# A change to a kernel

A Trainium2 kernel in Tile for eight cores. Each change is traced through the code before it is run; then its result is given, and at the end why.

## The inputs

From the reference program:

~~~python
kernel_name = 'mk_vit_tower_cls_d1_tok_img256_r4_722f26'
~~~

The reference program's inputs, by name, type and shape, before any split over the cores:

~~~text
x: bfloat16 [4, 64, 128, 64]
cls_tok: bfloat16 [1, 1, 64]
L0_tok_W: bfloat16 [64, 1152]
L0_attn_Wq: bfloat16 [64, 64]
L0_attn_bq: bfloat16 [64]
L0_attn_Wk: bfloat16 [64, 64]
L0_attn_bk: bfloat16 [64]
L0_attn_Wv: bfloat16 [64, 64]
L0_attn_bv: bfloat16 [64]
L0_attn_beta: bfloat16 [2]
L0_ffn_Wg: bfloat16 [64, 8]
L0_ffn_bg: bfloat16 [8]
L0_ffn_W1: bfloat16 [8, 64, 256]
L0_ffn_b1: bfloat16 [8, 256]
L0_ffn_W2: bfloat16 [8, 256, 64]
L0_ffn_b2: bfloat16 [8, 64]
~~~

## The kernel

This version passes the check below. Lines that stand in the diff are not repeated here, as marked.

~~~python
import math
import ml_dtypes
import numpy as np
import concourse.bass as bass
import concourse.tile as tile
from concourse import mybir
BF = mybir.dt.bfloat16
F32 = mybir.dt.float32
ALU = mybir.AluOpType
ACT = mybir.ActivationFunctionType
# ... lines 11 to 30 stand in the diff
    for f in range(16):
        for q in range(8):
# ... lines 33 to 43 stand in the diff
    pos = np.asarray(pos, np.float64)
    r = [np.full(pos.shape, first)]
# ... lines 46 to 167 stand in the diff
        dve.memset(ones1[:], 1.0)
# ... lines 169 to 357 stand in the diff
            mv = sb.tile([128, 3, 2], F32, name=f"mv{hf}")
            for i, k in enumerate(tiles):
                dve.scalar_tensor_tensor(h2[:, k, :], o[:, i, 0:64], rinv[:, i:i + 1], hres[:, k, :],
                                         ALU.mult, ALU.add)
# ... lines 362 to 369 stand in the diff
                dve.tensor_scalar(xn2[:, i, :], h2[:, k, :], mv[:, i, 0:1], rs[:, i:i + 1], ALU.subtract, ALU.mult)
                if i < 2:
# ... lines 372 to 384 stand in the diff
                m = 1 if i == 2 else 128
                pe.matmul(lg[0:m, i * 8:i * 8 + 8], lhsT=lh, rhs=wg[:], start=True, stop=True)
            lgv = lg[:, 0:n * 8].rearrange("p (n e) -> p n e", e=8)
            m8 = sb.tile([128, 3, 8], F32, name=f"m8{hf}")
            for i in range(n):
                dve.max(m8[:, i, :], lg[:, i * 8:i * 8 + 8])
            sm = sb.tile([128, 3], F32, name=f"sm{hf}")
            dve.tensor_tensor(sm[:, 0:n], m8[:, 0:n, 0], m8[:, 0:n, 1], ALU.add)
            dd = sb.tile([128, 3, 8], F32, name=f"dd{hf}")
            dve.scalar_tensor_tensor(dd[:, 0:n], sm[:, 0:n].unsqueeze(2).to_broadcast([128, n, 8]), -0.5, lgv,
                                     ALU.mult, ALU.add)
            mk = sb.tile([128, 3, 8], F32, name=f"mk{hf}")
# ... lines 397 to 416 stand in the diff
                for i in range(4):
                    e, c = ep * 2 + i // 2, i % 2
                    pe.matmul(hp[:, i * 256:i * 256 + 256], lhsT=w1[:, e, c::2], rhs=xn2t[:, cols],
# ... lines 420 to 456 stand in the diff
            cc.remote_dma_broadcast_einops(every[:].rearrange("p r k d -> p r (k d)"),
# ... lines 458 to 467 stand in the diff
~~~

## The check

Each version is built for the chip and then run in the instruction-level simulator with its race detector on. The run must end, and the outputs must be finite and agree with the reference within bounds. A version can fail by a data race, a semaphore race, a deadlock, NaN or inf, wrong values, a read of memory that it has not written, or a refusal by the build. The simulator fills memory that was never written with NaN and refuses most reads of bytes that still belong to an earlier tile. Tile gives a tile its slot at its first write; tiles of one tag take their slots in the order in which the code first writes them, while other ready work may be reordered; a deadlock over slots is found when the kernel is built.

## Change 1, to the kernel above

~~~diff
--- before.py
+++ after.py
@@ -11,20 +11,13 @@
 AX = mybir.AxisListType
 EPS = 1e-5
 SCALES = (24.0, 720.0)
-C_ID, C_NEG, C_HALF, C_CEN, C_AVG, C_DFT, C_I2, C_BSEL, C_END = (
-    0, 128, 256, 384, 512, 640, 768, 832, 960)
+C_ID, C_AVG, C_CEN, C_I2, C_BSEL, C_END = 0, 128, 256, 320, 384, 512
 def input_shard_spec():
     return {"x": (("core_a", "core_b"), None, None, None)}
 def _bf(a):
     return np.ascontiguousarray(a.astype(ml_dtypes.bfloat16))
-def _consts():
-    c = np.zeros((128, C_END))
-    c[:, C_ID:C_ID + 128] = np.eye(128)
-    c[:, C_NEG:C_NEG + 128] = -np.eye(128)
-    c[:, C_HALF:C_HALF + 128] = 0.5 * np.eye(128)
-    blk = np.kron(np.eye(2), np.ones((64, 64)) / 64.0)
-    c[:, C_CEN:C_CEN + 128] = np.eye(128) - blk
-    c[:, C_AVG:C_AVG + 128] = blk
+def _dft():
+    c = np.zeros((128, 128))
     t = np.arange(16)
     rows = [np.cos(2 * np.pi * f * t / 16) / 4 for f in range(9)]
     rows += [-np.sin(2 * np.pi * f * t / 16) / 4 for f in range(1, 8)]
@@ -33,11 +26,18 @@
             for jh in range(2):
                 for h in range(2):
                     for j in range(4):
-                        c[f * 8 + q, C_DFT + jh * 64 + q * 8 + h * 4 + j] = rows[f][8 * h + 4 * jh + j]
+                        c[f * 8 + q, jh * 64 + q * 8 + j * 2 + h] = rows[f][8 * h + 4 * jh + j]
+    return _bf(c)
+def _consts():
+    c = np.zeros((128, C_END))
+    c[:, C_ID:C_ID + 128] = np.eye(128)
+    c[:, C_AVG:C_AVG + 128] = np.kron(np.eye(2), np.ones((64, 64)) / 64.0)
+    cen = np.eye(64) - np.ones((64, 64)) / 64.0
+    c[:, C_CEN:C_CEN + 64] = np.concatenate([cen, cen], 0)
     c[:, C_I2:C_I2 + 64] = np.concatenate([np.eye(64), np.eye(64)], 0)
-    for p in (1, 2, 65, 66):
+    for p in (65, 66):
         c[0, C_BSEL + p] = 1
-    for p in (3, 4, 67, 68):
+    for p in (67, 68):
         c[1, C_BSEL + p] = 1
     return _bf(c)
 def _trig(pos, first):
@@ -46,122 +46,113 @@
     for T in SCALES:
         r += [np.cos(2 * np.pi * pos / T), np.sin(2 * np.pi * pos / T)]
     return np.stack(r)
-def _key_tables():
-    col = np.arange(512)
-    k, nh, v = col // 128, (col // 64) % 2, col % 64
-    n = nh * 4 + k
-    a = _trig(1 + v * 16 + n, 1.0)
-    b = _trig(1 + v * 16 + n + 8, 1.0)
-    cls = _trig([0], 1.0)
-    return _bf(np.concatenate([a, cls, b], 1))
-def _query_tables():
+def _tables():
     col = np.arange(512)
     k, nh, v = col // 128, (col // 64) % 2, col % 64
     out = []
-    for pid in range(8):
-        n = (pid % 2) * 8 + nh * 4 + k
-        q = np.concatenate([_trig(1 + v * 16 + n, 0.0), _trig([0], 0.0)], 1)
-        out.append(q)
+    for half in range(2):
+        own = 1 + v * 16 + half * 8 + nh * 4 + k
+        oth = 1 + v * 16 + (1 - half) * 8 + nh * 4 + k
+        out.append(np.concatenate([_trig(np.concatenate([own, [0], oth]), 1.0),
+                                   _trig(np.concatenate([own, [0]]), 0.0)], 1))
     return _bf(np.stack(out))
-def _sel_tables():
-    s = np.zeros((8, 128, 1), np.float32)
-    for pid in range(8):
-        s[pid, (pid % 2) * 64:(pid % 2) * 64 + 64] = 1.0
+def _sel():
+    s = np.zeros((2, 128, 2), np.float32)
+    s[0, :, 0] = 1.0
+    s[1, :, 1] = 1.0
     return s
 def kernel(tc: tile.TileContext, ins: dict, outs: list) -> None:
     nc = tc.nc
     out = outs[0]
     x = ins["x"]
     pe, dve, act, pool, sp = nc.tensor, nc.vector, nc.scalar, nc.gpsimd, nc.sync
+    fdr = nc.inline_tensor(_dft(), name="dftc")
     cdr = nc.inline_tensor(_consts(), name="cst")
-    kdr = nc.inline_tensor(_key_tables(), name="ktab")
-    qdr = nc.inline_tensor(_query_tables(), name="qtab")
-    sdr = nc.inline_tensor(_sel_tables(), name="stab")
+    tdr = nc.inline_tensor(_tables(), name="trig")
+    sdr = nc.inline_tensor(_sel(), name="stab")
     with (
         tc.sbuf_pool(name="sb", bufs=1) as sb,
         tc.sbuf_pool(name="wk", bufs=2) as wk,
-        tc.psum_pool(name="pb", bufs=3) as pb,
-        tc.psum_pool(name="ps", bufs=2) as ps,
+        tc.psum_pool(name="pb", bufs=2) as pb,
+        tc.psum_pool(name="ps", bufs=3) as ps,
+        tc.psum_pool(name="pa", bufs=1) as pa,
     ):
         def big():
             return pb.tile([128, 1024], F32, tag="big", name="big")
         def small():
             return ps.tile([128, 512], F32, tag="small", name="small")
-        pid = pool.partition_id()
+        def acc():
+            return pa.tile([128, 512], F32, tag="acc", name="acc")
+        row = lambda d: d.rearrange("(o p) -> o p", o=1)
+        col = lambda d: d.rearrange("(p o) -> p o", o=1)
+        warm = sb.tile([128, 512], BF, name="warm")
+        dve.memset(warm[:], 0.0)
         wf = sb.tile([128, 8, 64], BF, name="wf")
-        tw = ins["L0_tok_W"]
-        wv4 = tw[:, :].rearrange("(q i) (r f c) -> r f q i c", i=8, r=2, c=64)
+        wv4 = ins["L0_tok_W"][:, :].rearrange("(q i) (r f c) -> r f q i c", i=8, r=2, c=64)
+        dft = sb.tile([128, 128], BF, name="dft")
         cst = sb.tile([128, C_END], BF, name="cst")
-        xt = sb.tile([128, 17, 4, 64], BF, name="xt")
-        xsrc = x[0].rearrange("c (m jh j) v -> jh c m (j v)", jh=2, j=4)
+        act.dma_start(out=wf[0:72].rearrange("(f q) i c -> f q i c", q=8), in_=wv4[0])
+        act.dma_start(out=wf[72:128].rearrange("(f q) i c -> f q i c", q=8), in_=wv4[1, 1:8])
+        act.dma_start(out=dft[:], in_=fdr[:, :])
+        half_s = sp.partition_id() % 2
+        xt = sb.tile([128, 18, 4, 64], BF, name="xt")
+        xh = x[0].rearrange("c (hf m jh j) v -> hf jh c m (j v)", hf=2, jh=2, j=4)
+        own_src = xh[bass.ds(half_s, 1)].rearrange("a jh c m f -> (a jh) c m f")
+        oth_src = xh[bass.ds(1 - half_s, 1)].rearrange("a jh c m f -> (a jh) c m f")
+        xd = xt[:].rearrange("(jh c) m j v -> jh c m (j v)", jh=2)
+        for src, o in ((own_src, 0), (oth_src, 9)):
+            for m in (0, 4):
+                for jh in range(2):
+                    sp.dma_start(out=xd[jh, :, o + m:o + m + 4], in_=src[jh, :, m:m + 4])
+        act.dma_start(out=cst[:], in_=cdr[:, :])
+        half_p = pool.partition_id() % 2
+        blk8 = sb.tile([128, 4, 64], BF, name="blk8")
         padt = sb.tile([128, 64], BF, name="padt")
-        for f in range(9):
-            (sp if f % 2 else act).dma_start(out=wf[f * 8:f * 8 + 8, :, :], in_=wv4[0, f])
-        for f in range(7):
-            (sp if f % 2 else act).dma_start(out=wf[72 + f * 8:72 + f * 8 + 8, :, :], in_=wv4[1, f + 1])
-        sp.dma_start(out=cst[:], in_=cdr[:, :])
-        def xload(eng, jh, m0, m1):
-            eng.dma_start(
-                out=xt[jh * 64:jh * 64 + 64, m0:m1].rearrange("p m j v -> p m (j v)"),
-                in_=xsrc[jh, :, m0:m1])
-        xload(act, 0, 0, 9)
-        xload(sp, 1, 0, 9)
-        xload(act, 0, 9, 16)
-        xload(sp, 1, 9, 16)
+        xb = x[0].rearrange("c (m jh j) v -> m jh c (j v)", jh=2, j=4)
+        for jh in range(2):
+            pool.dma_start(out=blk8[jh * 64:jh * 64 + 64].rearrange("c j v -> c (j v)"), in_=xb[8, jh])
         pool.dma_start(out=padt[0:64, :], in_=x[0, :, 127, :])
         pool.dma_start(out=padt[64:128, :], in_=x[0, :, 127, :])
-        kta = sb.tile([69, 513], BF, name="kta")
-        ktb = sb.tile([128, 512], BF, name="ktb")
-        qta = sb.tile([69, 513], BF, name="qta")
-        qtb = sb.tile([128, 513], BF, name="qtb")
-        tqa = sb.tile([69, 513], BF, name="tqa")
-        tqb = sb.tile([5, 513], BF, name="tqb")
-        sel = sb.tile([128, 1], F32, name="sel")
-        pool.memset(ktb[0:64, :], 0.0)
-        pool.memset(qtb[0:64, :], 0.0)
-        pool.dma_start(out=kta[64:69, :], in_=kdr[:, 0:513])
-        pool.dma_start(out=ktb[0:5, :], in_=kdr[:, 513:1025])
-        pool.dma_start(out=tqa[64:69, :], in_=qdr[bass.ds(pid, 1), :, :].rearrange("a r c -> (a r) c"))
-        pool.dma_start(out=tqb[:], in_=qdr[bass.ds(pid, 1), :, :].rearrange("a r c -> (a r) c"))
-        pool.dma_start(out=sel[:], in_=sdr[bass.ds(pid, 1), :, :].rearrange("a r c -> (a r) c"))
+        sel = sb.tile([128, 2], F32, name="sel")
+        pool.dma_start(out=sel[:], in_=sdr[bass.ds(half_p, 1), :, :].rearrange("a r c -> (a r) c"))
         wq = sb.tile([64, 64], BF, name="wq")
-        wk_ = sb.tile([64, 2, 64], BF, name="wk_")
+        wkt = sb.tile([64, 64], BF, name="wkt")
         wvv = sb.tile([64, 64], BF, name="wvv")
         bq = sb.tile([64, 1], BF, name="bq")
         beta = sb.tile([2, 1], BF, name="beta")
-        hcls = sb.tile([64, 1], BF, name="hcls")
-        sp.dma_start(out=wq[:], in_=ins["L0_attn_Wq"][:, :])
-        sp.dma_start(out=wk_[:, 0, :], in_=ins["L0_attn_Wk"][:, :])
-        sp.dma_start(out=wk_[:, 1, :], in_=ins["L0_attn_Wk"][:, :])
-        sp.dma_start(out=wvv[:], in_=ins["L0_attn_Wv"][:, :])
-        col = lambda d: d.rearrange("(p o) -> p o", o=1)
-        row = lambda d: d.rearrange("(o p) -> o p", o=1)
-        sp.dma_start(out=bq[:], in_=col(ins["L0_attn_bq"][:]))
-        sp.dma_start(out=beta[:], in_=col(ins["L0_attn_beta"][:]))
-        sp.dma_start(out=hcls[:], in_=col(ins["cls_tok"][0, 0]))
+        uto = sb.tile([128, 512], BF, name="uto")
+        ut = sb.tile([128, 513], BF, name="ut")
+        kt = sb.tile([69, 1025], BF, name="kt")
+        qt = sb.tile([69, 513], BF, name="qt")
+        tq = sb.tile([69, 513], BF, name="tq")
         wva = sb.tile([69, 65], BF, name="wva")
-        wvb = sb.tile([128, 65], BF, name="wvb")
-        pool.memset(wva[:], 0.0)
-        pool.memset(wvb[:], 0.0)
-        pool.memset(wva[64:65, 64:65], 1.0)
-        pool.memset(wvb[0:1, 64:65], 1.0)
-        pool.dma_start(out=wva[64:65, 0:64], in_=row(ins["L0_attn_bv"][:]))
-        pool.dma_start(out=wvb[0:1, 0:64], in_=row(ins["L0_attn_bv"][:]))
         hres = sb.tile([128, 5, 64], F32, name="hres")
         clsb = sb.tile([1, 64], BF, name="clsb")
-        sp.dma_start(out=clsb[:], in_=ins["cls_tok"][0])
+        dve.memset(ut[64:128, 512:513], 0.0)
+        dve.memset(wva[:], 0.0)
+        dve.memset(wva[64:65, 64:65], 1.0)
+        act.dma_start(out=wq[:], in_=ins["L0_attn_Wq"][:, :])
+        act.dma_start(out=wkt[:], in_=ins["L0_attn_Wk"][:, :])
+        act.dma_start(out=wvv[:], in_=ins["L0_attn_Wv"][:, :])
+        pool.dma_start(out=ut[0:64, 512:513], in_=col(ins["cls_tok"][0, 0]))
+        pool.dma_start(out=bq[:], in_=col(ins["L0_attn_bq"][:]))
+        pool.dma_start(out=beta[:], in_=col(ins["L0_attn_beta"][:]))
+        pool.dma_start(out=kt[64:69, :], in_=tdr[bass.ds(half_p, 1), :, 0:1025].rearrange("a r c -> (a r) c"))
+        pool.dma_start(out=tq[64:69, :], in_=tdr[bass.ds(half_p, 1), :, 1025:1538].rearrange("a r c -> (a r) c"))
+        pool.dma_start(out=wva[64:65, 0:64], in_=row(ins["L0_attn_bv"][:]))
+        pool.dma_start(out=clsb[:], in_=ins["cls_tok"][0])
         w1 = sb.tile([65, 8, 256], BF, name="w1")
         w2 = sb.tile([128, 8, 2, 64], BF, name="w2")
         wg = sb.tile([65, 8], BF, name="wg")
         b2 = sb.tile([1, 512], BF, name="b2")
+        pool.dma_start(out=wg[0:64], in_=ins["L0_ffn_Wg"][:, :])
+        pool.dma_start(out=wg[64:65], in_=row(ins["L0_ffn_bg"][:]))
+        pool.dma_start(out=b2[:], in_=ins["L0_ffn_b2"][:, :].rearrange("(o e) d -> o (e d)", o=1))
         sp.dma_start(out=w1[0:64], in_=ins["L0_ffn_W1"][:, :, :].rearrange("e d h -> d e h"))
         sp.dma_start(out=w1[64:65].rearrange("p e h -> p (e h)"),
                      in_=ins["L0_ffn_b1"][:, :].rearrange("(o e) h -> o (e h)", o=1))
         sp.dma_start(out=w2[:].rearrange("p e c d -> p e (c d)"),
                      in_=ins["L0_ffn_W2"][:, :, :].rearrange("e (p c) d -> p e (c d)", c=2))
-        sp.dma_start(out=wg[0:64], in_=ins["L0_ffn_Wg"][:, :])
-        sp.dma_start(out=wg[64:65], in_=row(ins["L0_ffn_bg"][:]))
-        sp.dma_start(out=b2[:], in_=ins["L0_ffn_b2"][:, :].rearrange("(o e) d -> o (e d)", o=1))
         eps = sb.tile([128, 1], F32, name="eps")
         dve.memset(eps[:], EPS)
         ones1 = sb.tile([1, 128], BF, name="ones1")
@@ -169,189 +160,165 @@
         mhalf = sb.tile([128, 4], F32, name="mhalf")
         dve.memset(mhalf[:], -0.5)
         act.preload_act_table_set("natural_log_exp_and_others")
+        wps_ = big()
+        for i in range(12):
+            pe.matmul(wps_[:, 512:1024], lhsT=warm[:, 0:128], rhs=warm[:], start=True, stop=True)
         wps = small()
         for i in range(8):
             for jh in range(2):
                 pe.matmul(wps[jh * 64:jh * 64 + 64, i * 64:i * 64 + 64], lhsT=wf[:, i, :],
-                          rhs=cst[:, C_DFT + jh * 64:C_DFT + jh * 64 + 64], start=True, stop=True)
-        weff = sb.tile([128, 8, 64], BF, name="weff")
+                          rhs=dft[:, jh * 64:jh * 64 + 64], start=True, stop=True)
+        weff = sb.tile([128, 4, 128], BF, name="weff")
         wsrc = wps[:].rearrange("p (i q t) -> p t q i", i=8, q=8)
-        wdst = weff[:].rearrange("p t (q i) -> p t q i", i=8)
+        wdst = weff[:].rearrange("p j (h q i) -> p (j h) q i", h=2, i=8)
         dve.tensor_copy(wdst[:, 0:4], wsrc[:, 0:4])
         act.copy(wdst[:, 4:8], wsrc[:, 4:8])
-        sel8 = sb.tile([128, 1], F32, name="sel8")
-        dve.tensor_scalar(sel8[:], sel[:], 0.125, None, ALU.mult)
-        wq2 = sb.tile([64, 2, 64], BF, name="wq2")
-        pool.tensor_copy(wq2[:, 0], wq[:])
-        pool.tensor_copy(wq2[:, 1], wq[:])
+        tmp = sb.tile([128, 2, 5, 64], F32, name="tmp")
+        for i in range(2):
+            pool.tensor_scalar(tmp[:, i, 0:4], blk8[:], sel[:, i:i + 1], None, ALU.mult)
+            pool.tensor_scalar(tmp[:, i, 4], padt[:], sel[:, 1 - i:2 - i], None, ALU.mult)
+            pool.tensor_tensor(xt[:, 8 + 9 * i], tmp[:, i, 0:4], tmp[:, i, 4:5].to_broadcast([128, 4, 64]), ALU.add)
+        def tokens(o, dst):
+            u = big()
+            for m in (0, 4):
+                for j in range(4):
+                    pe.matmul(u[:, m * 64:m * 64 + 256], lhsT=weff[:, j, :], rhs=xt[:, o + m:o + m + 4, j, :],
+                              start=(j == 0), stop=(j == 3))
+            for j in range(4):
+                pe.matmul(u[:, 512:576], lhsT=weff[:, j, :], rhs=xt[:, o + 8, j, :], start=(j == 0), stop=(j == 3))
+            dv = dst[:, 0:512].rearrange("p (k nh v) -> p nh k v", k=4, nh=2)
+            act.copy(dv[0:64], u[0:64, 0:512].rearrange("p (nh k v) -> p nh k v", nh=2, k=4))
+            dve.tensor_copy(dv[64:128], u[64:128, 64:576].rearrange("p (nh k v) -> p nh k v", nh=2, k=4))
+        def ln1(src, n, dst, nm):
+            hv = big()
+            for g in range(2):
+                pe.matmul(hv[g * 64:g * 64 + 64, 0:n], lhsT=cst[:, C_CEN:C_CEN + 64], rhs=src[:, g * 256:g * 256 + n],
+                          start=True, stop=True)
+            sq = sb.tile([128, n], BF, name=f"sq{nm}")
+            act.activation(sq[:], hv[:, 0:n], ACT.Square)
+            pe.matmul(hv[:, 512:512 + n], lhsT=cst[:, C_AVG:C_AVG + 128], rhs=sq[:], start=True, stop=True)
+            rstd = sb.tile([128, n], F32, name=f"rstd{nm}")
+            act.activation(rstd[:], hv[:, 512:512 + n], ACT.Ln, bias=eps[:])
+            act.activation(rstd[:], rstd[:], ACT.Exp, scale=-0.5)
+            dve.tensor_tensor(dst[0:64, 0:256], hv[0:64, 0:256], rstd[0:64, 0:256], ALU.mult)
+            dve.tensor_tensor(dst[0:64, 256:256 + n], hv[64:128, 0:n], rstd[64:128, :], ALU.mult)
+        tokens(0, ut)
+        ln1(ut, 257, kt[:, 0:513], "a")
         aps = small()
-        wkf = wk_[:].rearrange("p a d -> p (a d)")
-        pe.matmul(aps[:, 0:128], lhsT=wq2[:].rearrange("p a d -> p (a d)"), rhs=wkf, start=True, stop=True)
-        pe.matmul(aps[:, 128:129], lhsT=wkf, rhs=bq[:], start=True, stop=True)
-        pe.matmul(aps[:, 129:130], lhsT=cst[0:2, C_BSEL:C_BSEL + 128], rhs=beta[:], start=True, stop=True)
-        sa = sb.tile([69, 128], BF, name="sa")
-        sbm = sb.tile([128, 128], BF, name="sbm")
-        scl = sb.tile([64, 128], BF, name="scl")
-        pool.memset(sa[64:69, :], 0.0)
-        pool.memset(sbm[0:64, :], 0.0)
-        dve.tensor_scalar(sa[0:64, :], aps[0:64, 0:128], sel8[0:64, :], None, ALU.mult)
-        dve.tensor_scalar(sbm[64:128, :], aps[64:128, 0:128], sel8[64:128, :], None, ALU.mult)
-        dve.tensor_scalar(scl[:], aps[0:64, 0:128], 0.125, None, ALU.mult)
-        uq = sb.tile([128, 1], F32, name="uq")
-        dve.tensor_scalar(uq[:], aps[:, 128:129], 0.125, None, ALU.mult)
-        bcol = sb.tile([128, 1], F32, name="bcol")
-        dve.tensor_copy(bcol[:], aps[:, 129:130])
-        seli = sb.tile([128, 64], BF, name="seli")
-        dve.tensor_scalar(seli[:], cst[:, C_I2:C_I2 + 64], sel[:], None, ALU.mult)
-        wvv2 = sb.tile([64, 128], BF, name="wvv2")
-        pool.tensor_copy(wvv2[:, 0:64], wvv[:])
-        pool.tensor_copy(wvv2[:, 64:128], wvv[:])
-        wvp = ps.tile([128, 64], BF, tag="small", name="wvp")
-        pe.transpose(wvp[:], wvv2[:], cst[0:64, C_ID:C_ID + 64])
-        dve.tensor_copy(wva[0:64, 0:64], wvp[0:64, :])
-        dve.tensor_copy(wvb[64:128, 0:64], wvp[64:128, :])
-        dve.tensor_scalar(qta[64:69, :], tqa[64:69, :], bcol[64:69, :], None, ALU.mult)
-        dve.tensor_scalar(qtb[0:5, :], tqb[:], bcol[0:5, :], None, ALU.mult)
-        def ln_cols(p0, h_sb, hc_ps, var_ps, sq, lnv, rstd, dst):
-            p1 = p0 + 64
-            pe.matmul(hc_ps, lhsT=cst[p0:p1, C_CEN + p0:C_CEN + p1], rhs=h_sb, start=True, stop=True)
-            act.activation(sq, hc_ps, ACT.Square)
-            pe.matmul(var_ps, lhsT=cst[p0:p1, C_AVG + p0:C_AVG + p1], rhs=sq, start=True, stop=True)
-            act.activation(lnv, var_ps, ACT.Ln, bias=eps[p0:p1])
-            act.activation(rstd, lnv, ACT.Exp, scale=-0.5)
-            dve.tensor_tensor(dst, hc_ps, rstd, ALU.mult)
-        cps = small()
-        csq = sb.tile([64, 1], BF, name="csq")
-        cl = sb.tile([64, 2], F32, name="cl")
-        ln_cols(0, hcls[:], cps[0:64, 0:1], cps[0:64, 1:2], csq[:], cl[:, 0:1], cl[:, 1:2], kta[0:64, 512:513])
-        pe.matmul(cps[:, 2:3], lhsT=scl[:], rhs=kta[0:64, 512:513], start=True, stop=True)
-        dve.tensor_scalar(qta[0:64, 512:513], cps[0:64, 2:3], uq[0:64, :], None, ALU.add)
-        dve.tensor_scalar(qtb[64:128, 512:513], cps[64:128, 2:3], uq[64:128, :], None, ALU.add)
-        ktcb = sb.tile([69, 128], BF, name="ktcb")
-        dve.tensor_copy(ktcb[:], kta[:, 512:513].to_broadcast([69, 128]))
-        pe.matmul(cps[:, 3:68], lhsT=ktcb[:], rhs=wva[:], start=True, stop=True)
-        vcb = sb.tile([128, 65], BF, name="vcb")
-        dve.tensor_copy(vcb[:], cps[:, 3:68])
-        pool.tensor_copy(xt[:, 16], padt[:].unsqueeze(1).to_broadcast([128, 4, 64]))
-        ht = sb.tile([128, 512], BF, name="ht")
-        sq = sb.tile([128, 512], BF, name="sq")
-        lnv = sb.tile([128, 512], F32, name="lnv")
-        rstd = sb.tile([128, 512], F32, name="rstd")
-        for g in range(2):
-            p0, p1 = g * 64, g * 64 + 64
-            tok = big()
-            for s in range(8):
-                h, j = s // 4, s % 4
-                pe.matmul(tok[p0:p1, 0:512], lhsT=weff[:, h * 4 + j, :],
-                          rhs=xt[:, g * 8 + h:g * 8 + h + 8, j, :].rearrange("p (nh k) v -> p k nh v", nh=2),
-                          start=(s == 0), stop=(s == 7))
-            dve.tensor_copy(ht[p0:p1, 0:256], tok[p0:p1, 0:256])
-            act.copy(ht[p0:p1, 256:512], tok[p0:p1, 256:512])
-            hv = big()
-            ln_cols(p0, ht[p0:p1, :], hv[p0:p1, 0:512], hv[p0:p1, 512:1024], sq[p0:p1, :],
-                    lnv[p0:p1, :], rstd[p0:p1, :], kta[0:64, 0:512] if g == 0 else ktb[64:128, :])
-        gps = big()
-        pe.matmul(gps[:, 0:512], lhsT=sa[:], rhs=kta[:, 0:512], start=True, stop=False)
-        pe.matmul(gps[:, 0:512], lhsT=sbm[:], rhs=ktb[:], start=False, stop=True)
-        act.activation(qta[0:64, 0:512], gps[0:64, 0:512], ACT.Identity, bias=uq[0:64, :])
-        dve.tensor_scalar(qtb[64:128, 0:512], gps[64:128, 0:512], uq[64:128, :], None, ALU.add)
-        vps = big()
-        vsb = sb.tile([128, 8, 65], BF, name="vsb")
-        for j in range(8):
-            if j < 4:
-                lh, rh = kta[:, j * 128:j * 128 + 128], wva[:]
-            else:
-                lh, rh = ktb[:, (j - 4) * 128:(j - 3) * 128], wvb[:]
-            o = (j // 4) * 512 + (j % 4) * 65
-            pe.matmul(vps[:, o:o + 65], lhsT=lh, rhs=rh, start=True, stop=True)
-        dve.tensor_copy(vsb[:, 0:4].rearrange("p j d -> p (j d)"), vps[:, 0:260])
-        act.copy(vsb[:, 4:8].rearrange("p j d -> p (j d)"), vps[:, 512:772])
-        hrp = small()
-        for k in range(4):
-            pe.matmul(hrp[:, k * 64:k * 64 + 64], lhsT=ht[:, k * 128:k * 128 + 128], rhs=seli[:], start=True, stop=True)
-        pool.memset(hres[:, 4, :], 0.0)
-        act.copy(hres[:, 0:4].rearrange("p k d -> p (k d)"), hrp[:, 0:256])
-        pool.tensor_copy(hres[0:1, 4, :], clsb[:])
+        pe.matmul(aps[0:64, 0:64], lhsT=wq[:], rhs=wkt[:], start=True, stop=True)
+        pe.matmul(aps[0:64, 64:65], lhsT=wkt[:], rhs=bq[:], start=True, stop=True)
+        pe.matmul(aps[:, 65:66], lhsT=cst[0:2, C_BSEL:C_BSEL + 128], rhs=beta[:], start=True, stop=True)
+        sa = sb.tile([64, 64], BF, name="sa")
+        dve.tensor_scalar(sa[:], aps[0:64, 0:64], 0.125, None, ALU.mult)
+        uq = sb.tile([128, 2], F32, name="uq")
+        dve.tensor_scalar(uq[0:64, 0:1], aps[0:64, 64:65], 0.125, None, ALU.mult)
+        dve.tensor_copy(uq[64:69, 1:2], aps[64:69, 65:66])
+        dve.tensor_scalar(qt[64:69, :], tq[64:69, :], uq[64:69, 1:2], None, ALU.mult)
+        wvp = ps.tile([64, 64], BF, tag="small", name="wvp")
+        pe.transpose(wvp[:], wvv[:], cst[0:64, C_ID:C_ID + 64])
+        dve.tensor_copy(wva[0:64, 0:64], wvp[:])
+        half = sb.tile([128, 128], BF, name="half")
+        pool.tensor_scalar(half[:], cst[:, C_ID:C_ID + 128], 0.5, None, ALU.mult)
+        neg = sb.tile([128, 128], BF, name="neg")
+        pool.tensor_scalar(neg[:], cst[:, C_ID:C_ID + 128], -1.0, None, ALU.mult)
+        g0, g1 = small(), small()
+        pe.matmul(g0[0:64, 0:256], lhsT=sa[:], rhs=kt[0:64, 0:256], start=True, stop=True)
+        pe.matmul(g1[0:64, 0:257], lhsT=sa[:], rhs=kt[0:64, 256:513], start=True, stop=True)
+        act.activation(qt[0:64, 0:256], g0[0:64, 0:256], ACT.Identity, bias=uq[0:64, 0:1])
+        dve.tensor_scalar(qt[0:64, 256:513], g1[0:64, 0:257], uq[0:64, 0:1], None, ALU.add)
+        tokens(9, uto)
+        ln1(uto, 256, kt[:, 513:1025], "b")
         mxr = sb.tile([128, 4], F32, name="mxr")
-        scp = small()
+        mxb = sb.tile([128, 4], BF, name="mxb")
+        lastp = small()
         for k in range(4):
             s = big()
             qs = slice(k * 128, k * 128 + 128)
-            pe.matmul(s[:, 0:512], lhsT=qta[:, qs], rhs=kta[:, 0:512], start=True, stop=True)
-            pe.matmul(s[:, 512:1024], lhsT=qtb[:, qs], rhs=ktb[:], start=True, stop=True)
-            pe.matmul(scp[:, k:k + 1], lhsT=qta[:, qs], rhs=kta[:, 512:513], start=True, stop=True)
+            pe.matmul(s[:, 0:512], lhsT=qt[:, qs], rhs=kt[:, 0:512], start=True, stop=True)
+            pe.matmul(s[:, 512:1024], lhsT=qt[:, qs], rhs=kt[:, 512:1024], start=True, stop=True)
+            pe.matmul(lastp[:, k:k + 1], lhsT=qt[:, qs], rhs=kt[:, 1024:1025], start=True, stop=True)
             dve.reduce_max(mxr[:, k:k + 1], s[:], AX.X)
-        mxb = sb.tile([128, 4], BF, name="mxb")
-        dve.tensor_tensor(mxb[:], mxr[:], scp[:, 0:4], ALU.max)
-        pcd = sb.tile([128, 4], F32, name="pcd")
-        pc = sb.tile([128, 4], F32, name="pc")
-        dve.scalar_tensor_tensor(pcd[:], mxb[:], -1.0, scp[:, 0:4], ALU.mult, ALU.add)
-        act.activation(pc[:], pcd[:], ACT.Exp)
+        dve.tensor_tensor(mxb[:], mxr[:], lastp[:, 0:4], ALU.max)
+        s = big()
+        pe.matmul(s[0:1, 0:512], lhsT=qt[:, 512:513], rhs=kt[:, 0:512], start=True, stop=True)
+        pe.matmul(s[0:1, 512:1024], lhsT=qt[:, 512:513], rhs=kt[:, 512:1024], start=True, stop=True)
+        pe.matmul(lastp[0:1, 4:5], lhsT=qt[:, 512:513], rhs=kt[:, 1024:1025], start=True, stop=True)
+        cmx = sb.tile([1, 1], F32, name="cmx")
+        dve.reduce_max(cmx[:], s[0:1, :], AX.X)
+        dve.tensor_tensor(cmx[:], cmx[:], lastp[0:1, 4:5], ALU.max)
         mrp = small()
         for k in range(4):
-            qs = slice(k * 128, k * 128 + 128)
-            pe.matmul(mrp[0:1, qs], lhsT=mxb[:, k:k + 1], rhs=cst[:, C_NEG:C_NEG + 128], start=True, stop=True)
-            pe.matmul(mrp[64:65, qs], lhsT=mxb[:, k:k + 1], rhs=cst[:, C_NEG:C_NEG + 128], start=True, stop=True)
-        dve.tensor_copy(qtb[0:1, 0:512], mrp[0:1, :])
-        act.copy(qta[64:65, 0:512], mrp[64:65, :])
-        cq = small()
-        for j in range(8):
-            if j < 4:
-                lh, rh = kta[:, j * 128:j * 128 + 128], qta[:, 512:513]
-            else:
-                lh, rh = ktb[:, (j - 4) * 128:(j - 3) * 128], qtb[:, 512:513]
-            pe.matmul(cq[:, j:j + 1], lhsT=lh, rhs=rh, start=True, stop=True)
-        cm = sb.tile([128, 1], BF, name="cm")
-        dve.reduce_max(cm[:], cq[:, 0:8], AX.X)
-        pe.matmul(cq[0:1, 16:144], lhsT=cm[:], rhs=cst[:, C_ID:C_ID + 128], start=True, stop=True)
-        pe.matmul(cq[0:1, 144:145], lhsT=kta[:, 512:513], rhs=qta[:, 512:513], start=True, stop=True)
-        cnm = sb.tile([1, 1], BF, name="cnm")
-        dve.tensor_reduce(cnm[:], cq[0:1, 16:145], AX.X, ALU.max, negate=True)
-        pe.matmul(cq[:, 160:161], lhsT=ones1[:], rhs=cnm[:], start=True, stop=True)
-        cnb = sb.tile([128, 1], F32, name="cnb")
-        dve.tensor_copy(cnb[:], cq[:, 160:161])
-        pq = sb.tile([128, 9], BF, name="pq")
-        act.activation(pq[:, 0:8], cq[:, 0:8], ACT.Exp, bias=cnb[:])
-        act.activation(pq[0:1, 8:9], cq[0:1, 144:145], ACT.Exp, bias=cnb[0:1])
+            pe.matmul(mrp[64:65, k * 128:k * 128 + 128], lhsT=mxb[:, k:k + 1], rhs=neg[:], start=True, stop=True)
+        dve.tensor_copy(qt[64:65, 0:512], mrp[64:65, :])
+        dve.tensor_scalar(qt[64:65, 512:513], cmx[:], -1.0, None, ALU.mult)
+        vsb = sb.tile([128, 8, 65], BF, name="vsb")
+        kcol = [j * 128 if j < 4 else j * 128 + 1 for j in range(8)]
+        def values(g):
+            vps = small()
+            for j in range(4):
+                c0 = kcol[g * 4 + j]
+                pe.matmul(vps[:, j * 65:j * 65 + 65], lhsT=kt[:, c0:c0 + 128], rhs=wva[:], start=True, stop=True)
+            dve.tensor_copy(vsb[:, g * 4:g * 4 + 4].rearrange("p j d -> p (j d)"), vps[:, 0:260])
+        ops = acc()
+        def scores(hf, g):
+            s = big()
+            for j in range(4):
+                c0 = kcol[g * 4 + j]
+                pe.matmul(s[:, j * 256:j * 256 + 256], lhsT=kt[:, c0:c0 + 128], rhs=qt[:, hf * 256:hf * 256 + 256],
+                          start=True, stop=True)
+            p = wk.tile([128, 4, 256], BF, name=f"p{hf}{g}", bufs=1)
+            act.activation(p[:].rearrange("p a b -> p (a b)"), s[:], ACT.Exp)
+            return p
+        def pv(hf, g, p):
+            for kk in range(2):
+                k = hf * 2 + kk
+                for j in range(4):
+                    pe.matmul(ops[:, k * 65:k * 65 + 65], lhsT=p[:, j, kk * 128:kk * 128 + 128],
+                              rhs=vsb[:, g * 4 + j, :], start=(g == 0 and j == 0 and k == 0), stop=(g == 1 and j == 3),
+                              skip_group_check=True)
+        pt = {}
+        pt[0, 0] = scores(0, 0)
+        values(0)
+        pt[1, 0] = scores(1, 0)
+        pv(0, 0, pt[0, 0])
+        pv(1, 0, pt[1, 0])
+        ktcb = sb.tile([69, 128], BF, name="ktcb")
+        pool.tensor_copy(ktcb[:], kt[:, 512:513].to_broadcast([69, 128]))
+        cps = small()
+        pe.matmul(cps[:, 0:65], lhsT=ktcb[:], rhs=wva[:], start=True, stop=True)
+        for k in range(4):
+            pe.matmul(cps[:, 65 + k:66 + k], lhsT=qt[:, k * 128:k * 128 + 128], rhs=kt[:, 512:513], start=True, stop=True)
+        vcb = sb.tile([128, 65], BF, name="vcb")
+        dve.tensor_copy(vcb[:], cps[:, 0:65])
+        pc = sb.tile([128, 4], F32, name="pc")
+        act.activation(pc[:], cps[:, 65:69], ACT.Exp)
+        hrp = small()
+        for k in range(4):
+            pe.matmul(hrp[:, k * 64:k * 64 + 64], lhsT=ut[:, k * 128:k * 128 + 128], rhs=cst[:, C_I2:C_I2 + 64],
+                      start=True, stop=True)
+        pool.memset(hres[:, 4, :], 0.0)
+        dve.tensor_copy(hres[:, 0:4].rearrange("p k d -> p (k d)"), hrp[:, 0:256])
+        pool.tensor_copy(hres[0:1, 4, :], clsb[:])
+        pt[0, 1] = scores(0, 1)
+        values(1)
+        pv(0, 1, pt[0, 1])
         xn2t = sb.tile([65, 513], BF, name="xn2t")
         pool.memset(xn2t[64:65, :], 1.0)
         h2 = sb.tile([128, 5, 64], F32, name="h2")
         ot = [sb.tile([128, 3, 65], F32, name=f"ot{i}") for i in range(2)]
-        pool.memset(ot[0][:, 2, :], 1.0)
+        pool.memset(ot[1][:, 2, :], 1.0)
         wts = sb.tile([128, 5, 8], F32, name="wts")
-        for hf in range(2):
+        def ln2(hf):
             cols = slice(hf * 256, hf * 256 + 256)
-            ops = small()
-            for g in range(2):
-                s = big()
-                for j in range(4):
-                    if g == 0:
-                        lh, rh = kta[:, j * 128:j * 128 + 128], qta[:, cols]
-                    else:
-                        lh, rh = ktb[:, j * 128:j * 128 + 128], qtb[:, cols]
-                    pe.matmul(s[:, j * 256:j * 256 + 256], lhsT=lh, rhs=rh, start=True, stop=True)
-                p = wk.tile([128, 4, 256], BF, name="p")
-                act.activation(p[:].rearrange("p a b -> p (a b)"), s[:], ACT.Exp)
-                for kk in range(2):
-                    for j in range(4):
-                        pe.matmul(ops[:, kk * 65:kk * 65 + 65], lhsT=p[:, j, kk * 128:kk * 128 + 128],
-                                  rhs=vsb[:, g * 4 + j, :], start=(g == 0 and j == 0 and kk == 0), stop=(g == 1 and j == 3),
-                                  skip_group_check=True)
             o = ot[hf]
-            n = 2
-            tiles = [2 * hf, 2 * hf + 1]
+            tiles = [2 * hf, 2 * hf + 1] + ([4] if hf else [])
+            n = len(tiles)
             for kk in range(2):
                 k = tiles[kk]
-                dve.scalar_tensor_tensor(o[:, kk, :], vcb[:], pc[:, k:k + 1], ops[:, kk * 65:kk * 65 + 65],
+                dve.scalar_tensor_tensor(o[:, kk, :], vcb[:], pc[:, k:k + 1], ops[:, k * 65:k * 65 + 65],
                                          ALU.mult, ALU.add)
-            if hf == 0:
-                oc = small()
-                for j in range(8):
-                    pe.matmul(oc[0:1, 0:65], lhsT=pq[:, j:j + 1], rhs=vsb[:, j, :], start=(j == 0), stop=False)
-                pe.matmul(oc[0:1, 0:65], lhsT=pq[0:1, 8:9], rhs=vcb[0:1, :], start=False, stop=True)
-                dve.tensor_copy(o[0:1, 2, :], oc[0:1, 0:65])
-                n = 3
-                tiles = [0, 1, 4]
+            if hf:
+                dve.tensor_copy(o[0:1, 2, :], cq[0:1, 64:129])
             rinv = sb.tile([128, 3], F32, name=f"rinv{hf}")
             dve.reciprocal(rinv[:, 0:n], o[:, 0:n, 64])
             st = sb.tile([128, 3, 6], F32, name=f"st{hf}")
@@ -362,8 +329,12 @@
                 dve.bn_stats(st[:, i, :], h2[:, k, :])
                 dve.bn_aggr(mv[:, i, :], st[:, i, :])
             rs = sb.tile([128, 3], F32, name=f"rs{hf}")
-            dve.tensor_scalar(rs[:, 0:n], mv[:, 0:n, 1], EPS, None, ALU.add)
-            pool.tensor_tensor(rs[:, 0:n], rs[:, 0:n], mhalf[:, 0:n], ALU.pow)
+            if hf == 0:
+                act.activation(rs[:, 0:n], mv[:, 0:n, 1], ACT.Ln, bias=eps[:])
+                act.activation(rs[:, 0:n], rs[:, 0:n], ACT.Exp, scale=-0.5)
+            else:
+                dve.tensor_scalar(rs[:, 0:n], mv[:, 0:n, 1], EPS, None, ALU.add)
+                pool.tensor_tensor(rs[:, 0:n], rs[:, 0:n], mhalf[:, 0:n], ALU.pow)
             xn2 = sb.tile([128, 3, 64], BF, name=f"xn2{hf}")
             tp = ps.tile([64, 512], BF, tag="small", name="tp")
             for i, k in enumerate(tiles):
@@ -372,13 +343,12 @@
                     pe.transpose(tp[:, i * 128:i * 128 + 128], xn2[:, i, :], cst[:, C_ID:C_ID + 128])
                 else:
                     pe.transpose(tp[:, 256:257], xn2[0:1, i, :], cst[0:1, C_ID:C_ID + 1])
-            dve.tensor_copy(xn2t[0:64, cols], tp[:, 0:256])
-            if hf == 0:
-                dve.tensor_copy(xn2t[0:64, 512:513], tp[:, 256:257])
-        for hf in range(2):
-            n = 3 if hf == 0 else 2
+            w = 257 if hf else 256
+            dve.tensor_copy(xn2t[0:64, hf * 256:hf * 256 + w], tp[:, 0:w])
+        def gate(hf):
+            n = 3 if hf else 2
             lg = small()
-            if hf == 0:
+            if hf:
                 dve.memset(lg[:, 16:24], 0.0)
             for i in range(n):
                 lh = xn2t[:, 512:513] if i == 2 else xn2t[:, (2 * hf + i) * 128:(2 * hf + i + 1) * 128]
@@ -397,20 +367,27 @@
             dve.tensor_tensor(mk[:, 0:n], lgv, m8[:, 0:n, 1:2].to_broadcast([128, n, 8]), ALU.is_ge)
             th = sb.tile([128, 3, 8], F32, name=f"th{hf}")
             act.activation(th[:, 0:n], dd[:, 0:n], ACT.Tanh)
-            dve.scalar_tensor_tensor(wts[:, 2 * hf:2 * hf + 2], th[:, 0:2], 1.0, mk[:, 0:2], ALU.add, ALU.mult)
-            if hf == 0:
-                dve.scalar_tensor_tensor(wts[:, 4:5], th[:, 2:3], 1.0, mk[:, 2:3], ALU.add, ALU.mult)
+            dve.scalar_tensor_tensor(wts[:, 2 * hf:2 * hf + n], th[:, 0:n], 1.0, mk[:, 0:n], ALU.add, ALU.mult)
+        ln2(0)
+        pt[1, 1] = scores(1, 1)
+        cq = small()
+        for j in range(8):
+            pe.matmul(cq[:, j:j + 1], lhsT=kt[:, kcol[j]:kcol[j] + 128], rhs=qt[:, 512:513], start=True, stop=True)
+        pe.matmul(cq[0:1, 8:9], lhsT=kt[:, 512:513], rhs=qt[:, 512:513], start=True, stop=True)
+        pq = sb.tile([128, 9], BF, name="pq")
+        act.activation(pq[:, 0:8], cq[:, 0:8], ACT.Exp)
+        act.activation(pq[0:1, 8:9], cq[0:1, 8:9], ACT.Exp)
+        for j in range(8):
+            pe.matmul(cq[0:1, 64:129], lhsT=pq[:, j:j + 1], rhs=vsb[:, j, :], start=(j == 0), stop=False)
+        pe.matmul(cq[0:1, 64:129], lhsT=pq[0:1, 8:9], rhs=vcb[0:1, :], start=False, stop=True)
+        pv(1, 1, pt[1, 1])
+        gate(0)
         mine = sb.tile([128, 5, 64], BF, name="mine")
         pool.memset(mine[:, 4, :], 0.0)
-        for hf in range(2):
+        def experts(hf):
             cols = slice(hf * 256, hf * 256 + 256)
-            y = big()
-            for kk in range(2):
-                pe.matmul(y[:, kk * 512:kk * 512 + 512], lhsT=ones1[:], rhs=b2[:], start=True, stop=False,
-                          skip_group_check=True)
             z = sb.tile([128, 2, 8, 64], BF, name=f"z{hf}")
-            yv = y[:].rearrange("p (k e d) -> p k e d", k=2, e=8)
-            f = small()
+            f = acc()
             fv = f[:, 0:128].rearrange("p (k d) -> p k d", k=2)
             for ep in range(4):
                 hp = big()
@@ -420,37 +397,46 @@
                               start=True, stop=True)
                 hb = wk.tile([128, 4, 256], BF, name="hb")
                 act.activation(hb[:].rearrange("p a b -> p (a b)"), hp[:], ACT.Gelu)
+                y = small()
+                yv = y[:, 0:256].rearrange("p (k e d) -> p k e d", k=2, e=2)
+                for kk in range(2):
+                    pe.matmul(y[:, kk * 128:kk * 128 + 128], lhsT=ones1[:], rhs=b2[:, ep * 128:ep * 128 + 128],
+                              start=(kk == 0), stop=False, skip_group_check=True)
                 for i in range(4):
                     e, c = ep * 2 + i // 2, i % 2
                     for kk in range(2):
-                        pe.matmul(yv[:, kk, e, :], lhsT=hb[:, i, kk * 128:kk * 128 + 128], rhs=w2[:, e, c, :],
+                        pe.matmul(yv[:, kk, i // 2, :], lhsT=hb[:, i, kk * 128:kk * 128 + 128], rhs=w2[:, e, c, :],
                                   start=False, stop=(c == 1), skip_group_check=True)
                 es = slice(ep * 2, ep * 2 + 2)
-                dve.tensor_tensor(z[:, :, es, :], yv[:, :, es, :],
+                dve.tensor_tensor(z[:, :, es, :], yv,
                                   wts[:, 2 * hf:2 * hf + 2, es].unsqueeze(3).to_broadcast([128, 2, 2, 64]), ALU.mult)
                 for e in range(ep * 2, ep * 2 + 2):
-                    pe.matmul(fv, lhsT=cst[:, C_HALF:C_HALF + 128], rhs=z[:, :, e, :], start=(e == 0), stop=(e == 7))
+                    pe.matmul(fv, lhsT=half[:], rhs=z[:, :, e, :], start=(e == 0), stop=(e == 7))
             dve.tensor_tensor(mine[:, 2 * hf:2 * hf + 2, :], fv, h2[:, 2 * hf:2 * hf + 2, :], ALU.add)
-            if hf == 0:
-                hp = small()
-                for i in range(16):
-                    pe.matmul(hp[:, i:i + 1], lhsT=w1[:, i // 2, i % 2::2], rhs=xn2t[:, 512:513], start=True, stop=True)
-                hcb = sb.tile([128, 16], BF, name="hcb")
-                act.activation(hcb[:], hp[:, 0:16], ACT.Gelu)
-                yc = small()
-                pe.matmul(yc[0:1, :], lhsT=ones1[:, 0:1], rhs=b2[:], start=True, stop=False, skip_group_check=True)
-                for i in range(16):
-                    e, c = i // 2, i % 2
-                    pe.matmul(yc[0:1, e * 64:e * 64 + 64], lhsT=hcb[:, i:i + 1], rhs=w2[:, e, c, :], start=False,
-                              stop=(c == 1), skip_group_check=True)
-                zc = sb.tile([1, 8, 64], BF, name="zc")
-                dve.tensor_tensor(zc[:], yc[0:1, :].rearrange("p (e d) -> p e d", e=8),
-                                  wts[0:1, 4, :].unsqueeze(2).to_broadcast([1, 8, 64]), ALU.mult)
-                fc = small()
-                for e in range(8):
-                    pe.matmul(fc[0:1, 0:64], lhsT=cst[0:1, C_HALF:C_HALF + 1], rhs=zc[:, e, :], start=(e == 0),
-                              stop=(e == 7))
-                dve.tensor_tensor(mine[0:1, 4, :], fc[0:1, 0:64], h2[0:1, 4, :], ALU.add)
+        def experts_cls():
+            hp = small()
+            for i in range(16):
+                pe.matmul(hp[:, i:i + 1], lhsT=w1[:, i // 2, i % 2::2], rhs=xn2t[:, 512:513], start=True, stop=True)
+            hcb = sb.tile([128, 16], BF, name="hcb")
+            act.activation(hcb[:], hp[:, 0:16], ACT.Gelu)
+            yc = small()
+            pe.matmul(yc[0:1, :], lhsT=ones1[:, 0:1], rhs=b2[:], start=True, stop=False, skip_group_check=True)
+            for i in range(16):
+                e, c = i // 2, i % 2
+                pe.matmul(yc[0:1, e * 64:e * 64 + 64], lhsT=hcb[:, i:i + 1], rhs=w2[:, e, c, :], start=False,
+                          stop=(c == 1), skip_group_check=True)
+            zc = sb.tile([1, 8, 64], BF, name="zc")
+            dve.tensor_tensor(zc[:], yc[0:1, :].rearrange("p (e d) -> p e d", e=8),
+                              wts[0:1, 4, :].unsqueeze(2).to_broadcast([1, 8, 64]), ALU.mult)
+            fc = small()
+            for e in range(8):
+                pe.matmul(fc[0:1, 0:64], lhsT=half[0:1, 0:1], rhs=zc[:, e, :], start=(e == 0), stop=(e == 7))
+            dve.tensor_tensor(mine[0:1, 4, :], fc[0:1, 0:64], h2[0:1, 4, :], ALU.add)
+        experts(0)
+        ln2(1)
+        gate(1)
+        experts_cls()
+        experts(1)
         every = sb.tile([128, 8, 5, 64], BF, name="every")
         with tc.collective(replica_groups=[list(range(8))], shared_outs=[every[:]], sems=1) as cc:
             (recv,) = cc.sems
@@ -458,10 +444,9 @@
                                            mine[:].rearrange("p k d -> p (k d)"),
                                            remote_sem=recv, repeat="R p f -> S p R f")
             cc.wait_inc(recv, 16, acquire=[every[:]])
-        for b in range(4):
-            dst = out[b, 1:1025, :].rearrange("(v hf nh k) d -> nh hf v (k d)", hf=2, nh=2, k=4)
-            for nh in range(2):
-                for hf in range(2):
-                    (sp if hf else act).dma_start(
-                        out=dst[nh, hf], in_=every[nh * 64:nh * 64 + 64, 2 * b + hf, 0:4, :].rearrange("p k d -> p (k d)"))
-            sp.dma_start(out=out[b, 0:1, :], in_=every[0:1, 2 * b, 4, :])
+        ov = out[:, 1:1025, :].rearrange("b (v hf nh k) d -> hf nh v b (k d)", hf=2, nh=2, k=4)
+        ev = every[:, :, 0:4, :].rearrange("p (b hf) k d -> p hf b (k d)", hf=2)
+        for nh in range(2):
+            for hf in range(2):
+                (sp if nh else act).dma_start(out=ov[hf, nh], in_=ev[nh * 64:nh * 64 + 64, hf])
+        sp.dma_start(out=out[:, 0, :].rearrange("(o b) d -> o b d", o=1), in_=every[0:1, 0:8:2, 4, :])
~~~

### Trace

1. Hunks in order.
 - Constants: `_dft` is split out, `C_CEN` becomes two stacked 64-row centring blocks, and `C_BSEL` keeps only columns 65 to 68.
 - Tables: one `[2, 5, 1538]` trig table and a `[2, 128, 2]` selector, indexed by half instead of core.
 - Pools: `big` 3 to 2 slots (4 banks), `small` 2 to 3 (3 banks), new `acc` 1.
 - Loads: `wf` in two DMAs, and `xt` has 18 blocks with register offsets.
 - Tokens, LayerNorm, scores, values: one `kt` `[69, 1025]` and one `qt` `[69, 513]` replace the a/b pairs.
 - Cls moves to `hf` 1. `experts(0)` now precedes `ln2(1)`. Output DMAs are merged.

2. PSUM total: 2×2 + 3 + 1 = 8 banks, exactly the eight that the Trainium skill's PSUM page gives. It fits.

3. Does `xt` hold the right blocks? `own_src` fills 0..7 and `oth_src` fills 9..16. Slots 8 and 17 come from `pool.tensor_tensor(xt[:, 8 + 9 * i], ...)`. Half 0, i=0: blk8·1 + pad·0, the block after 7. Half 0, i=1: blk8·0 + pad·1, since `sel[:, 1 - i:2 - i]` is column 0. Half 1 swaps them. All 18 slots are written, and `blk8`, `padt` and `sel` are loaded whole.

4. Weights. `_dft` puts column `q * 8 + j * 2 + h`, so `wsrc` index t is (j h) and `wdst` is (j h) q i. `weff[:, j, :]` then gives h=0 on rows 0..63 and h=1 on 64..127. In `tokens`, `u[0:64, 0:512]` takes block k and `u[64:128, 64:576]` takes block k+1, which is the 16-row patch. The later group start in bank 0 (m=4) clears bits only, not the finished m=0 columns. The second bank holds 512..575, written by its own group. Closed.

5. `ln1`, n=257. g=0 reads columns 0..256, g=1 reads 256..512. Column 512 has rows 0..63 from `cls_tok` and rows 64..127 from `dve.memset(ut[64:128, 512:513], 0.0)`. `lhsT=cst[:, C_CEN:C_CEN + 64]` sums the two halves and centres. The last write takes `hv[64:128, 0:n]` and `rstd[64:128, :]`, both starting in one quadrant, into partitions 0..63 of `kt`. `kt` columns 256..512 are then filled, and for "b" 513..1024. Rows 64..68 come from the table. Every byte of `kt` has a writer.

6. Row 64 of `qt`: `tq` row 0 is 0.0 for the max pass, and `uq[64:69, 1:2]` is finite. Later `mrp` writes -max, and `dve.tensor_scalar(qt[64:65, 512:513], cmx[:], -1.0, ...)` fills the cls column. `kt` row 64 is 1.0, so exponents stay near or below zero. Maxima cover columns 0..1023 from `s` and 1024 from `lastp`. `kcol` gives 0,128,256,384,513,...,897; the last run ends at 1025. Column 512 is added through `pc` and `vcb`. Each key counts once.

7. `ops` accumulates four 65-column groups in one bank, with start only at g=0, j=0, k=0. The PSUM page says that bits cleared by that start make k=1, 2, 3 overwrite first and add later. The other groups rely on coming later on TensorE, as they do in the code; `pv(1, 0)` also needs `pt[1, 0]`. `ops` owns its bank, so nothing else clears it. `y` does the same with `start=(kk == 0)`: columns 0..127 start, 128..255 overwrite. Closed.

8. Can the single `acc` slot jam? `ops` is last read in `ln2(1)` (k=2, 3), yet `experts(0)` writes `f` before that in code order. The first `pe.matmul(fv, ...)` must wait for the release. Do the `ln2(1)` reads need `f`? They need `pv(1, 1)`, `vcb` and `pc`, all earlier. Other ready work may be scheduled past the blocked matmul, so the `ops` reads can go ahead.
 The other tags in that stretch must also move. `hp` frees after Gelu, `y` after `z`, and `z` goes into its own buffer without needing `f`. `cq` holds one `small` slot until `ln2(1)`, leaving two for `lg`, four `y` and `tp`. No tile in that chain needs `f`, so the cycle does not form.

9. `ln2(1)`: tiles [2, 3, 4], `ot[1]` slot 2 is memset to 1.0 before `o[0:1, 2, :]` is overwritten from `cq[0:1, 64:129]`. `ot[0]` slot 2 is unused at n=2. `gate(1)` writes `wts[:, 2:5]`; `gate(0)` writes 0..1; the cls path reads index 4 after that. `xn2t` columns 256..512 take `tp[:, 0:257]`. `lg[:, 16:24]` is memset for the rows beyond the cls.

10. Does the cls sum overwrite `cq` scores too soon? It is fed by `pq`, which already holds both exponentials. Engines: Pool operands `blk8`, `padt`, `cst`, `kt`, `clsb` and `rs` all lie in SBUF, so the GpSimd ban on PSUM is respected.

11. The `wf` load: `act.dma_start(out=wf[0:72].rearrange("(f q) i c -> f q i c", q=8), in_=wv4[0])`. The SBUF side is f (8 rows, 9 counts), q (1 row, 8 counts), i, c. The skill's DMA page warns that a non-leading dim stepping whole partitions builds and runs but mis-addresses. Here f and q are adjacent and merge into one dim of 72 rows, in order, unlike the transposed `(k p) f -> p k f`. Whether the DRAM side, four irreducible dims, forces the split to be kept is not shown by the printed lines. If kept and modelled literally, q=1 would land a row further along in the same partition, leaving `wf` partly unwritten. This stays open. The second load covers rows 72..127, 7×8 = 56.

12. Output: token v·16 + hf·8 + nh·4 + k matches `ov`, and `ev` slot 2b + hf matches rank order. Pieces are 64×4×256 on both sides. Cls takes ranks 0, 2, 4, 6. The four DMAs plus cls are disjoint.

13. Weighing. Index arithmetic, banks, writers and slots close. The nearest thing to a jam, `f` behind `ops`, closes on the independence of `ln2(1)`'s reads. The remaining risk is the partition-split `wf` load, which could be refused or mis-addressed but whose flat addresses are right. The forecast is a pass; the riskiest new access is the first `fv` write, closed by `scalar_tensor_tensor(o[:, kk, :], ..., ops[...])` needing nothing of `f`.

Verdict before the run: it passes the check (chance of passing: 66 in 100).

### Result

The version read memory that it had not written, or went out of bounds.

~~~text
concourse.bass_interp.WorkerFailure: Worker process crashed during simulation: 1 (exit code 1), 2 (exit code 1), 3 (exit code 1), 4 (exit code 1), 7 (exit code 1), 8 (exit code 1)
Worker 1 raised ValueError: wf_111: access pattern [[4096, 9], [64, 64], [1, 64]] at element offset 0, with 2-byte elements, spans bytes [0, 8192) of each partition, counted from the tensor's first byte there, but the tensor's bytes there are [0, 1024). On trn2 a run past the end does not wrap into the next partition: it lands on whatever is allocated after the tensor in the same one. Keep the access inside the tensor, or allocate one tensor that covers the whole range
(The other workers' errors are in this exception's `raised`, and on stderr.)
~~~

## Trying a fix

Step 11 found this: in `wf[0:72].rearrange("(f q) i c -> f q i c", q=8)`, q's 512-element step merges with i into `[64, 64]` behind `[4096, 9]`. That claims 8192 bytes against `wf`'s 1024. One DMA per f keeps q alone in dim 0; `wf[72:128]` needs it too.

~~~diff
--- before.py
+++ after.py
@@ -92,6 +92,8 @@
         dft = sb.tile([128, 128], BF, name="dft")
         cst = sb.tile([128, C_END], BF, name="cst")
-        act.dma_start(out=wf[0:72].rearrange("(f q) i c -> f q i c", q=8), in_=wv4[0])
-        act.dma_start(out=wf[72:128].rearrange("(f q) i c -> f q i c", q=8), in_=wv4[1, 1:8])
+        for f in range(9):
+            act.dma_start(out=wf[f * 8:f * 8 + 8, :, :], in_=wv4[0, f])
+        for f in range(7):
+            act.dma_start(out=wf[72 + f * 8:72 + f * 8 + 8, :, :], in_=wv4[1, f + 1])
         act.dma_start(out=dft[:], in_=fdr[:, :])
         half_s = sp.partition_id() % 2
~~~

Each destination now has eight partitions in dim 0 and 512 contiguous elements, 1024 bytes, per row. Nine loads fill rows 0 to 71 and seven fill 72 to 127, so `wf` is whole and no space is added. The `xd[jh, ...]` loads index the split away and stay legal. The failing run had already got through the build, so slots fit. What remains is a later race or wrong value that the early stop hid. Chance of passing: 77 in 100.

The patched version passed the check.

The pass shows outputs within bounds, so `wf` is filled rightly as far as they depend on it, and no second fault that this check catches hid behind the first; the patched version was not run on a chip. The patch cures the fault and writes no explicit wait into the code. It gives up the two merged loads for sixteen, all issued from `act`. The mend of `wf[72:128]` follows from its equal form; no run tested it alone. The printed lines show no other place to mend.

## Why change 1 failed

The rule comes from the Trainium skill's DMA page and the message: an SBUF operand's partition comes from dim 0 alone, and every later step runs inside that partition's row.

Here q and i fold on both sides. In SBUF, q steps 8·64 = 512 elements and i steps 64; in DRAM the row is q·8 + i, so q and i fold there as well. The folded run is 64·64·2 = 8192 bytes in each partition. The `wf[72:128]` load has the same form with seven counts of f.

A chip would be harmed, by the skill's account: such a pattern builds, runs and lands in unrelated SBUF bytes, measured on trn2. This kernel itself was not run there.

Before the change, the loop wrote `wf[f * 8:f * 8 + 8, :, :]` from `wv4[0, f]`, so dim 0 stepped one row and i and c stayed inside it.

The trace in hindsight. Step 11 reached the right line and cited the right warning, then left it open. The try's words "Step 11 found this" therefore say too much: the fold of q with i into `[64, 64]` comes from the message, not from step 11. It said that f and q "merge into one dim of 72 rows", where the message keeps f alone in dim 0 as `[4096, 9]`, and called the DRAM side "four irreducible dims". That is false. In `"(q i) (r f c) -> r f q i c"` q and i are the outer and inner parts of one row index, so they fold into 64 rows, while f, a column offset, cannot fold with q. The printed strings showed q as a non-leading partition step on `wf`. The contrast with `(k p) f -> p k f` did not help either, because the skill's warning covers any non-leading dim that steps whole partitions.

Step 13 then fell back on "flat addresses are right", which is the reading that the skill rejects for SBUF. Its claim that index arithmetic and writers close was false for `wf`, and so was the forecast of a pass. It also named the `fv` write as the riskiest access. The `acc` slot order of step 8 remains in the patched version and did not jam.

To carry over. When several DMAs into an SBUF tile are merged by splitting its partition axis into two dims, the inner one becomes a step inside the partition, unless the split is indexed away, as in the `xd[jh, ...]` loads.
